# A change to a kernel

A Trainium2 kernel in raw Bass. Each change is traced through the code before it is run; then its result is given, and at the end why.

## The inputs

From the reference program:

~~~python
kernel_name = 'mk_adaln_d1_jaxref_r8_867e32'
_drawn_inputs = setup_inputs
def setup_inputs(seed: int=0):
    np.random.seed(seed)
    _w = jnp.asarray
    def _L0_attn_setup():
        import jax, jax.numpy as jnp
        import numpy as np
        import math
        D_MODEL = 128
        NUM_HEADS = 16
        D_K = D_MODEL // NUM_HEADS
        B, S = (2, 256)
        def _linear_weight(key, out_f, in_f):
            return jax.random.normal(key, (out_f, in_f), jnp.float32) * math.sqrt(2.0 / in_f)
        key = jax.random.key(seed)
        ks = jax.random.split(key, 5)
        x = jax.random.normal(ks[0], (B, S, D_MODEL), jnp.float32)
        return {'x': x, 'Wq': _linear_weight(ks[1], D_MODEL, D_MODEL), 'bq': jnp.zeros((D_MODEL,), jnp.float32), 'Wk': _linear_weight(ks[2], D_MODEL, D_MODEL), 'bk': jnp.zeros((D_MODEL,), jnp.float32), 'Wv': _linear_weight(ks[3], D_MODEL, D_MODEL), 'bv': jnp.zeros((D_MODEL,), jnp.float32), 'Wo': _linear_weight(ks[4], D_MODEL, D_MODEL), 'bo': jnp.zeros((D_MODEL,), jnp.float32)}
    _L0_attn_in = _L0_attn_setup()
    def _L0_ffn_setup():
        import jax, jax.numpy as jnp
        import numpy as np
        B, T, E = (2, 256, 128)
        NEXP, TOPK, INTER = (8, 2, 176)
        key = jax.random.key(seed)
        ks = jax.random.split(key, 5)
        s = 0.02
        return {'x': jax.random.normal(ks[0], (B, T, E), dtype=jnp.float32), 'gate_w': jax.random.normal(ks[1], (NEXP, E), dtype=jnp.float32) * s, 'wg': jax.random.normal(ks[2], (NEXP, INTER, E), dtype=jnp.float32) * s, 'wu': jax.random.normal(ks[3], (NEXP, INTER, E), dtype=jnp.float32) * s, 'wd': jax.random.normal(ks[4], (NEXP, E, INTER), dtype=jnp.float32) * s}
    _L0_ffn_in = _L0_ffn_setup()
    _L0_c = _w((lambda *s: np.random.randn(*s).astype(np.float32) * 0.05)(16, 128))
    _L0_wmod = _w((lambda *s: np.random.randn(*s).astype(np.float32) * 0.05)(128, 6 * 128) * 128 ** (-0.5))
    _d = {'L0_attn_x': _L0_attn_in['x'], 'L0_attn_Wq': _L0_attn_in['Wq'], 'L0_attn_bq': _L0_attn_in['bq'], 'L0_attn_Wk': _L0_attn_in['Wk'], 'L0_attn_bk': _L0_attn_in['bk'], 'L0_attn_Wv': _L0_attn_in['Wv'], 'L0_attn_bv': _L0_attn_in['bv'], 'L0_attn_Wo': _L0_attn_in['Wo'], 'L0_attn_bo': _L0_attn_in['bo'], 'L0_ffn_gate_w': _L0_ffn_in['gate_w'], 'L0_ffn_wg': _L0_ffn_in['wg'], 'L0_ffn_wu': _L0_ffn_in['wu'], 'L0_ffn_wd': _L0_ffn_in['wd'], 'L0_c': _L0_c, 'L0_wmod': _L0_wmod}
    _x0 = _d['L0_attn_x']
    _d['L0_attn_x'] = jax.random.normal(jax.random.fold_in(jax.random.key(seed), 1), (16, 512, 128), dtype=_x0.dtype)
    del _x0
    return _d
def setup_inputs(seed=0):
    import zlib
    import numpy as np
    out = dict(_drawn_inputs(seed))
    spreads = {'L0_attn_bq': (0.0, 0.687),
     'L0_attn_bk': (0.0, 0.8),
     'L0_attn_bv': (0.0, 0.1),
     'L0_attn_bo': (0.0, 0.327)}
    factors = {'L0_ffn_gate_w': 8.0, 'L0_ffn_wg': 8.0, 'L0_ffn_wu': 8.0, 'L0_ffn_wd': 8.0}
    for name, (base, spread) in spreads.items():
        noise = np.random.default_rng([zlib.crc32(name.encode()), seed]).standard_normal(out[name].shape)
        drawn = base * np.exp(spread * noise) if base else spread * noise
        out[name] = jnp.asarray(drawn.astype(out[name].dtype))
    for name, factor in factors.items():
        out[name] = (out[name] * factor).astype(out[name].dtype)
    return out
~~~

## The kernel

This version passes the check below. Parts that the changes do not touch are left out, as marked.

~~~python
import math
from contextlib import ExitStack
import concourse.bass as bass
import numpy as np
from concourse import mybir
F32 = mybir.dt.float32
BF16 = mybir.dt.bfloat16
I32 = mybir.dt.int32
U32 = mybir.dt.uint32
ALU = mybir.AluOpType
ACT = mybir.ActivationFunctionType
AX = mybir.AxisListType
P = 128
NB, S, D = 16, 512, 128
NH, DK = 16, 8
NE, INTER = 8, 176
QT = S // P
NT = NB * QT
HID = NE * INTER
NC = HID // P
HALF = INTER // 2
EPS = 1e-5
SCALE = 1.0 / math.sqrt(DK)
PAIRS = NH // 2
GROUP = 4
NG = NH // GROUP
NS = NB * NG
# ... lines 28 to 30 left out
VW = 32
STACK_DMAS = 18
# ... lines 33 to 39 stand in the diff
FULL = SBB * QT
REGION = FULL + 1
REGIONS = NE + 1
TILES = 2 * SBB * QT + NE
X_ROWS = NSB * REGIONS * REGION * P
XW = D + 2
BLANKS = 2 * NSB * NE
Y_ROWS = 2 * NB * S + BLANKS * P
# ... lines 48 to 61 stand in the diff
        return f(n)
    assert f(n + 4) - f(n + 2) == f(n + 2) - f(n)
# ... lines 64 to 72 left out
    before = i - TURN if i >= TURN else max(j for j in range(last + 1) if j % TURN == i % TURN) - last - 1
    return i % TURN, i - before
def along(eng, sem, f, q, d):
    v = f(q) if d is None else d * (f(q + 1) - f(q)) + f(q)
    if not isinstance(v, int) or v > 0:
        eng.wait_ge(sem, v)
# ... lines 79 to 82 left out
        step = {5: ("h2T", b - 2, NB), 9: ("score", b - 2, NB), 14: ("where", b - 2, NB)}.get(k)
    elif r == 0:
        step = ("shift", s + 1, NS)
    elif r == 1:
        step = ("o", s - 2, NS)
    else:
        step = {3: ("v", b + 1, NB), 6: ("hT", b + 2, NB), 7: ("oT", b - 1, NB), 10: ("y", b - 1, NB),
                11: ("x1", b - 1, NB), 14: ("q", b + 2, NB), 15: ("k", b + 2, NB)}.get(k)
# ... lines 91 to 96 left out
def adaln_block(nc, x, Wq, bq, Wk, bk, Wv, bv, Wo, bo, gate_w, wg, wu, wd, c, wmod,
                ident_c, tri_c, rank_c, slots_c, map_c, place_c, out):
    with ExitStack() as ctx:
        def sb(name, shape, dt=F32):
            return ctx.enter_context(nc.sbuf_tensor(name, shape, dt))
        def sem(name):
            return ctx.enter_context(nc.semaphore(name))
# ... lines 104 to 110 left out
        ident = sb("ident", [P, P])
        identb = sb("identb", [P, P], BF16)
        tri = sb("tri", [P, P])
        ones = sb("ones", [P, P])
        blank = sb("blank", [P, XW - 1 + BLANKS])
        place = sb("place", [P, 2 * QT + BLANKS])
        maps = sb("maps", [1, MAP_N])
# ... lines 118 to 136 left out
        probs = sb("probs", [P, 2, GROUP, QT * S])
# ... lines 138 to 146 left out
        q_st = [[sb(f"q_st{i}_{side}", [P, PAIRS, S], BF16) for side in range(2)] for i in range(2)]
        k_st = [sb(f"k_st{i}", [P, PAIRS, S], BF16) for i in range(2)]
# ... lines 149 to 158 left out
        one = sb("one", [P, 1])
# ... lines 160 to 180 left out
        before = sb("before", [P, 2, NE])
        chosen_n = sb("chosen_n", [P, NE])
# ... lines 183 to 194 stand in the diff
        hid = [part(INTER) for _ in range(2)]
        hid_t = [part(2 * P)[0:HALF] for _ in range(2)]
        y_sum = [part(2 * S) for _ in range(2)]
# ... lines 198 to 220 stand in the diff
        misc_bf = misc.bitcast(BF16)
# ... lines 222 to 250 left out
        exps_done = sem("exps_done")
# ... lines 252 to 257 left out
        x1_stored = sem("x1_stored")
# ... lines 259 to 263 left out
        h2_ready = sem("h2_ready")
# ... lines 265 to 273 stand in the diff
        xt_ready = sem("xt_ready")
        xt_taken = sem("xt_taken")
# ... lines 276 to 278 left out
        hidt_ready = sem("hidt_ready")
# ... lines 280 to 286 stand in the diff
        gates_loaded = sem("gates_loaded")
        last_loaded = [sem(f"last_loaded{i}") for i in range(SBB)]
# ... lines 289 to 292 left out
        SETUP_W, SETUP_GC, SETUP_MOD, SETUP_FFN = 0, 1, 2, 3
        FFN_GROUPS = ([(w, c0, min(4, NC - c0), P) for w in range(2) for c0 in range(0, NC, 4)]
# ... lines 295 to 300 stand in the diff
            def load_const(dst, src):
# ... lines 302 to 349 left out
            def load_x_r(n, d):
                wait(sp, misc_drained, lambda n: at["x1", n - 1] + 1 if n else 0, n, d)
                b = batch_of(n, d)
                sp.dma_start(x_r[:, :, :], x[b].rearrange("(t p) d -> p t d", p=P)).then_inc(xr_loaded, 16)
                sp.dma_start(prm_t[:, :], prm_d[b]).then_inc(xr_loaded, 16)
# ... lines 355 to 391 left out
            def store_x1(n, d):
                wait(sp, misc_drained, lambda n: at["x1", n] + 1, n, d)
                b = batch_of(n, d)
                sp.dma_start(x1_d[b].rearrange("(t p) d -> p t d", p=P), x1_s[:, :, :]).then_inc(x1_stored, 16)
            def load_row(n, d):
                wait(sp, route_step, lambda n: ROUTE_STEPS * (n - 1), n, d)
                b = batch_of(n, d)
                sp.dma_start(row[n % 2][:, :], row_d[bass.ds(b, 1), 0:ROW_G].to_broadcast([P, ROW_G])
                             ).then_inc(row_loaded[n % 2], 16)
            def batch(b, d=None):
                if b + 2 < NB:
                    load_x_a(b + 2, d)
                if 0 <= b < NB:
                    stack_shift(b, 1, d)
                if b + 1 < NB:
                    store_parts(1, b + 1, d)
                    load_stacks(b + 1, d)
                if 0 <= b - 1 < NB:
                    load_x_r(b - 1, d)
                if 0 <= b < NB:
                    stack_shift(b, 2, d)
                if 0 <= b < NB:
                    stack_shift(b, 3, d)
                if b + 1 < NB:
                    stack_shift(b + 1, 0, d)
                if 0 <= b - 1 < NB:
                    store_x1(b - 1, d)
                    load_row(b - 1, d)
                if b + 2 < NB:
                    store_parts(0, b + 2, d)
# ... lines 422 to 426 left out
            for i in range(NSB):
                for e in range(NE):
                    r0 = ((i * REGIONS + NE) * REGION + e) * P
                    n = (NSB + i) * NE + e
                    sp.dma_start(xs_d[r0:r0 + P, :], blank[:, n:n + XW]).then_inc(blank_stored, 16)
# ... lines 432 to 439 stand in the diff
                    skip_runtime_bounds_check_because="a place within its expert's region, or behind its last row")[1]
            def fill(i):
                for e in range(0, NE, 4):
                    n = NE * i + e
                    for j, r0 in enumerate(values(fill_row[:, n:n + 4], X_ROWS - P)):
                        sp.dma_start(xs_d[bass.ds(r0, P), :], blank[:, n + j:n + j + XW]).then_inc(filled, 16)
            def load_tile(m, q, d, row):
                along(sp, y_stored[m % SLOTS], lambda q: 16 * ((PAIR * q + m) // SLOTS), q, d)
                sp.dma_start(x_in[m % SLOTS], xs_d[bass.ds(row, P), :]).then_inc(x_loaded[m % SLOTS], 16)
# ... lines 449 to 453 left out
            def load_sums(j, q, d):
# ... lines 455 to 460 left out
                sp.dma_start(gate_l[j], row_d[bass.ds(b, 1), ROW_G:ROW_N].to_broadcast([P, D])).then_inc(sums_loaded[j], 16)
            def store_out(j, q, d):
                along(sp, sum_step[j], lambda q: 6 * (q - LAG + 1), q, d)
                n = 2 * (q - LAG) + j
                b = n if d is None else d * 2 + n
# ... lines 466 to 498 stand in the diff
                sp.dma_start(by_tile(x1_last[i]), x1_d[NB - SBB + i].rearrange("(t p) d -> p t d", p=P)
                             ).then_inc(last_loaded[i], 16)
            pair(NPAIR - 1)
            for m in range(SLOTS):
                sp.wait_ge(y_stored[m], 16 * NTILE // SLOTS)
# ... lines 504 to 515 left out
        def _(pe):
# ... lines 517 to 545 left out
            def misc_step(kind, n, g, d):
# ... lines 547 to 585 left out
                elif kind == "where":
# ... lines 587 to 592 left out
                    mm = pe.matmul(misc[:, 0:QT * NE], ones[:, :], before[:, 0:1, :].to_broadcast([P, QT, NE]),
                                   start=False, stop=True)
                mm.then_inc(misc_filled, 1)
            def misc_steps(b, k, end, d):
                step = misc_at(b, k, end)
                if step:
                    kind, n = step
                    if kind in ("shift", "o"):
# ... lines 601 to 608 stand in the diff
                    side, j = hh % 2, 2 * g + hh // 2
                    hs, gs, bs = hh ^ 1, (g + 2) % NG, b + (g + 2) // NG
                    side_s, js = hs % 2, 2 * gs + hs // 2
                    for t in range(QT):
                        if exps:
                            if hh == 0 and t == 0:
                                wait(pe, shift_stacked, lambda b: 64 * (NG * b + g + 1), b, d)
                            bank, ago = turn(QT * k + t)
# ... lines 617 to 628 left out
                    if 0 <= s - 1 < NS:
# ... lines 630 to 635 left out
                        for i in range(GROUP):
                            mm = pe.matmul(ps[VW * i:VW * (i + 1), PV_BANK, :], v_aug[bp % 2][:, hh, GROUP * gp + i, :],
                                           probs[:, gp % 2, i, S * hh:S * (hh + 1)], start=(hh == 0), stop=(hh == QT - 1))
# ... lines 639 to 644 stand in the diff
            for b in range(-1, FIRST):
                batch(b)
# ... lines 647 to 662 stand in the diff
                for i, w in enumerate((wg_t, wu_t)):
                    mm = pe.matmul(ps[:, GU_BANK + m % 2, INTER * i:INTER * (i + 1)], x_t[m % 2],
                                   w[:, :, :].rearrange("p c h -> p (c h)")[:, bass.ds(e * INTER, INTER)],
                                   start=True, stop=True)
                mm.then_inc(gu_ready, 1)
            def turn_hidden(m, q, d):
# ... lines 669 to 675 stand in the diff
                along(pe, hidt_taken, lambda q: PAIR * q + m + 1, q, d)
                along(pe, y_taken, lambda q: PAIR * q + m - 1, q, d)
                for i in range(2):
                    mm = pe.matmul(ps[:, Y_BANK + m % 2, 0:D], hid_t[m % 2][:, P * i:P * (i + 1)],
# ... lines 680 to 682 left out
            def pair(q, d=None):
                experts = {}
                def read_experts(m, back=0):
                    place_q = slice(q - back, q - back + 1) if d is None else bass.ds(d + (q - back), 1)
                    experts.update(zip(range(m - back * PAIR, min(m + 4, PAIR) - back * PAIR), nc.values_load_multi_w_load_instructions(
                        tile_expert[:, place_q, m:m + 4].rearrange("p q m -> p (q m)"),
                        engines=[mybir.EngineType.PE], min_val=0, max_val=NE - 1,
                        skip_runtime_bounds_check_because="a count of at most NE experts, limited to NE - 1")[1]))
                if PAIR * q < NTILE:
                    read_experts(0)
                for m in range(PAIR):
                    i = PAIR * q + m
                    if i + 1 < NTILE:
                        turn_rows(m + 1, q, d)
                    if i < NTILE:
                        up(m, q, d, experts[m])
                        if m % 4 == 2 and m + 2 < PAIR:
                            read_experts(m + 2)
                    if m == 0 and i:
                        read_experts((PAIR - 2) // 4 * 4, 1)
                    if 0 <= i - 1 < NTILE:
# ... lines 704 to 713 stand in the diff
        def _(act):
# ... lines 715 to 719 left out
            bank = ps[:, SETUP_W % 2, :]
# ... lines 721 to 746 left out
            def misc_drain(kind, n, d):
# ... lines 748 to 761 left out
                elif kind == "y":
# ... lines 763 to 770 stand in the diff
                        if hh == 0 and t == 2 and 0 <= s - 2 < NS:
# ... lines 772 to 774 left out
                            act.copy(o_aug[g % 2][:, :], ps[:, PV_BANK, :]).then_inc(pv_taken, 1)
# ... lines 776 to 779 left out
                        step = misc_at(b, k, 0)
                        if t == 1 and step and step[0] == "h2T":
                            misc_drain(*step, d)
                    if k == 13 and 0 <= b - 2 < NB:
                        wait(act, route_step, lambda b: ROUTE_STEPS * (b - 2) + 13, b, d)
                        act.activation(odds[:, 0, :], top[:, 3, :], ACT.Exp).then_inc(odds_ready, 1)
                    if 2 <= k < 2 + QT and b + 2 < NB:
                        normalise(b + 2, d, [k - 2])
# ... lines 788 to 793 stand in the diff
            misc_drain("k", 0, None)
            for b in range(-1, FIRST):
                batch(b)
# ... lines 797 to 811 stand in the diff
                        act.activation(silu[m % 2], ps[:, GU_BANK + m % 2, 0:INTER], ACT.Silu).then_inc(silu_done, 1)
                    if 0 <= i - 2 < NTILE:
                        along(act, y_ready, lambda q: PAIR * q + m - 1, q, d)
# ... lines 815 to 825 stand in the diff
        def _(dve):
            steps = [0]
            def settled(ins):
                steps[0] += 1
                ins.then_inc(dve_step, 1)
                dve.wait_ge(dve_step, steps[0])
# ... lines 832 to 963 left out
            def norm_step(i, n, d):
# ... lines 965 to 969 left out
                else:
# ... lines 971 to 975 left out
                    elif i % 3 == 2:
                        ins = dve.scalar_tensor_tensor(t, y, -0.5, y, ALU.mult, ALU.mult)
                    elif i % 3 == 0:
                        ins = dve.tensor_tensor(t, t, v, ALU.mult)
                    else:
                        ins = dve.scalar_tensor_tensor(y, t, 1.5, y, ALU.add, ALU.mult)
# ... lines 982 to 984 left out
            NORM_AT = [54 + i for i in range(LN_STEPS)]
            ROUTER_AT = ([BATCH_TILES + 38 + i for i in range(14)]
                         + [BATCH_TILES + 58 + i for i in range(13)])
            def later_steps(b, spot, d):
                for lag in (1, 2, 3):
                    n, place = b - lag, BATCH_TILES * (lag - 1) + spot
                    if 0 <= n < NB:
                        if place in NORM_AT:
# ... lines 993 to 1000 stand in the diff
                    for t in range(QT):
# ... lines 1002 to 1023 left out
                    if looks and hh == GROUP - 1:
# ... lines 1025 to 1029 left out
                        dve.tensor_scalar(high, m, -1.0, None, ALU.mult).then_inc(shift_high, 1)
                        wait(dve, shift_high, lambda b: NG * b + g + 3, b, d)
                        dve.scalar_tensor_tensor(low, m, -1.0, high, ALU.mult, ALU.subtract).then_inc(shift_ready, 1)
                    step = misc_at(b, k, 1)
                    if step and step[0] in ("shift", "o"):
# ... lines 1035 to 1086 stand in the diff
            def sum_part(j, i, q, d):
# ... lines 1088 to 1094 left out
                if op == 0:
                    ins = dve.tensor_tensor(y, y, y_sum[j][:, S + half * S // 2:S + (half + 1) * S // 2], ALU.add)
                elif op == 1:
                    ins = gated(y, gate_l[j])
                else:
                    ins = dve.tensor_tensor(y, y, x1_l[j][:, own], ALU.add)
                ins.then_inc(sum_step[j], 1)
            SUM_AT = [PAIR - 8, PAIR - 7]
            def pair(q, d=None):
                for m in range(PAIR):
                    i = PAIR * q + m
# ... lines 1106 to 1124 stand in the diff
            pair(NPAIR)
# ... lines 1126 to 1135 left out
        def _(pool):
# ... lines 1137 to 1163 left out
            def second_norm(n, d):
                rstd, nmr = (ln2[:, v, :].unsqueeze(2).to_broadcast([P, QT, D]) for v in (1, 2))
                scale, shift_by = (row[n % 2][:, c0:c0 + D].unsqueeze(1).to_broadcast([P, QT, D]) for c0 in (ROW_C, ROW_S))
                to, again = (h2[n % 2][:, v, :, 0:D] for v in range(2))
                wait(pool, row_loaded[n % 2], lambda n: 16 * (n // 2 + 1), n, d)
                wait(pool, route_step, lambda n: ROUTE_STEPS * n, n, d)
                wait(pool, ln_step, lambda n: LN_STEPS * (n + 1), n, d)
                pool.tensor_tensor(to, x1_s[:, :, :], rstd, ALU.mult).then_inc(ln2_step, 1)
                wait(pool, ln2_step, lambda n: 3 * n + 1, n, d)
                pool.tensor_tensor(to, to, nmr, ALU.add).then_inc(ln2_step, 1)
                wait(pool, ln2_step, lambda n: 3 * n + 2, n, d)
                pool.tensor_tensor(to, to, scale, ALU.mult).then_inc(ln2_step, 1)
# ... lines 1176 to 1185 stand in the diff
                if 0 <= b - 2 < NB:
                    second_norm(b - 2, d)
                if 0 <= b - 3 < NB:
                    scatter(b - 3, d)
                if b + 2 < NB:
                    split("q", b + 2, d)
                    split("k", b + 2, d)
            split("q", 0, None)
            split("k", 0, None)
            for b in range(-1, FIRST):
                batch(b)
# ... lines 1197 to 1214 stand in the diff
def shape_constants():
# ... lines 1216 to 1218 left out
    slots = np.zeros((NB, 2 + NE), f32)
# ... lines 1220 to 1229 stand in the diff
            "rank_c": np.ascontiguousarray(rank), "slots_c": slots, "map_c": maps.astype(f32)[None, :], "place_c": place.astype(f32)}
# ... lines 1231 to 1242 left out
~~~

## The check

Each version is built for the chip and then run in the instruction-level simulator with its race detector on. The run must end, and the outputs must be finite and agree with the reference within bounds. A version can fail by a data race, a semaphore race, a deadlock, NaN or inf, wrong values, a read of memory that it has not written, or a refusal by the build. The simulator fills memory that was never written with NaN and refuses most reads of bytes that still belong to an earlier tile.

## Change 1, to the kernel above

~~~diff
--- before.py
+++ after.py
@@ -33,7 +33,7 @@
 PRM = 12
 RSTD, NMR, CA, SA, GA, GABO = 0, 4, 8, 9, 10, 11
 ST_BANK, S_BANK, PV_BANK, MISC_BANK = 0, 3, 6, 7
-XT_BANK, GU_BANK, HT_BANK, Y_BANK = 0, 2, 4, 6
+XT_BANK, GU_BANK, HT_BANK, Y_BANK = 0, 1, 3, 4
 TURN = 3
 SBB = 8
 NSB = NB // SBB
@@ -48,14 +48,18 @@
 NTILE = NSB * TILES
 PAIR = 2 * TILES // SBB
 NPAIR = NTILE // PAIR
-SLOTS = 9
-AHEAD = 4
+SLOTS = 18
+AHEAD = 7
 LAG = SBB // 2
 PADDED = -(-PAIR // 4) * 4
 ROW_C, ROW_S, ROW_KEEP, ROW_AT, ROW_BASE, ROW_G = (sum((D, D, 1, 1, NE)[:i]) for i in range(6))
 ROW_N = ROW_G + D
-MAP_TILE, MAP_TRI, MAP_THR, MAP_BASE, MAP_FILL, MAP_N = (sum((TILES, NE * NE, FULL, NTILE, NSB * NE)[:i]) for i in range(6))
+MAP_TILE, MAP_TRI, MAP_THR, MAP_FILL, MAP_N = (sum((TILES, NE * NE, FULL, NSB * NE)[:i]) for i in range(5))
+MAP_STEPS = 14
 ROOT_SEED = float(0x5F3759DF)
+LATE = [(NB, k) for k in range(GROUP, NH)] + [(NB + 1, k) for k in range(NH)] + [(NB + 2, k) for k in range(2)]
+LATE_PAIRS = 2
+MAP_BURST = 3
 LN_STEPS, ROUTE_STEPS = 12, 25
 def lin(f, n, d):
     if d is None:
@@ -183,12 +187,13 @@
         chosen_all = sb("chosen_all", [P, NB, NE])
         rows_f = sb("rows_f", [P, 2 * QT])
         rows_o = sb("rows_o", [P, 2 * QT], U32)
-        spare = probs[:, :, :, :].rearrange("p a b s -> p (a b s)")
-        taken = [0]
-        def part(n):
-            taken[0] += n
-            return spare[:, taken[0] - n:taken[0]]
-        x_in = [part(XW) for _ in range(SLOTS)]
+        def parts(area):
+            taken = [0]
+            def part(n):
+                taken[0] += n
+                return area[:, taken[0] - n:taken[0]]
+            return part
+        part = parts(probs[:, :, :, :].rearrange("p a b s -> p (a b s)"))
         y_out = [part(D) for _ in range(SLOTS)]
         x_t = [part(P) for _ in range(2)]
         silu = [part(INTER) for _ in range(2)]
@@ -198,23 +203,24 @@
         x1_l = [part(S) for _ in range(2)]
         gate_l = [part(D) for _ in range(2)]
         gate_last = part(SBB * D)
-        y_last = [q_st[i // 4][i // 2 % 2][:, :, :].rearrange("p j s -> p (j s)").bitcast(F32)[:, 2 * S * (i % 2):2 * S * (i % 2 + 1)]
-                  for i in range(SBB)]
-        x1_last = [k_st[i // 4][:, :, :].rearrange("p j s -> p (j s)").bitcast(F32)[:, S * (i % 4):S * (i % 4 + 1)]
-                   for i in range(SBB)]
-        counts = part(NSB * NE).rearrange("p (s e) -> p s e", e=NE)
-        needs = part(NSB * NE * FULL)[0:1]
-        need = part(NSB * NE)[0:1]
-        uptos = part(NSB * NE * NE)[0:1]
-        upto = part(NSB * NE)[0:1]
-        done = part(NSB * TILES * NE)[0:1]
-        owner = part(NTILE)[0:1]
-        start = part(NTILE + PADDED)[0:1]
-        taken[0] += -taken[0] % 4
-        first_row = part(8)[0:1].bitcast(I32)
+        x1_last = [part(S) for _ in range(SBB)]
+        y_last = [part(2 * S) for _ in range(SBB // 2)]
+        def stack(st):
+            return st[:, :, :].rearrange("p j s -> p (j s)").bitcast(F32)
+        x_in = [stack((q_st[0][0], k_st[0])[i % 2])[:, XW * (i // 2):XW * (i // 2 + 1)] for i in range(SLOTS)]
+        part = parts(stack(q_st[0][1]))
         tile_row = part(NPAIR * PADDED)[0:1].bitcast(I32).rearrange("p (q m) -> p q m", m=PADDED)
         tile_expert = part(NPAIR * PADDED)[0:1].bitcast(I32).rearrange("p (q m) -> p q m", m=PADDED)
         fill_row = part(NSB * NE)[0:1].bitcast(I32)
+        counts = part(NE)
+        needs = part(NE * FULL)[0:1].rearrange("p (e k) -> p e k", k=FULL)
+        need = part(NE)[0:1]
+        uptos = part(NE * NE)[0:1].rearrange("p (e f) -> p e f", f=NE)
+        upto = part(NE)[0:1]
+        done = part(TILES * NE)[0:1].rearrange("p (i e) -> p i e", e=NE)
+        owner = part(TILES)[0:1]
+        start = part(TILES)[0:1]
+        y_last = y_last + [stack(q_st[1][i // 2])[:, 2 * S * (i % 2):2 * S * (i % 2 + 1)] for i in range(SBB - len(y_last))]
         gone = sb("gone", [P, 1])
         ps = ctx.enter_context(nc.psum_tensor("ps", [P, 8, S], F32))
         misc = ps[:, MISC_BANK, :]
@@ -265,9 +271,8 @@
         route_step = sem("route_step")
         odds_ready = sem("odds_ready")
         scattered = sem("scattered")
-        counts_ready = sem("counts_ready")
         counts_summed = sem("counts_summed")
-        map_ready = sem("map_ready")
+        map_step = sem("map_step")
         filled = sem("filled")
         x_loaded = [sem(f"x_loaded{i}") for i in range(SLOTS)]
         y_stored = [sem(f"y_stored{i}") for i in range(SLOTS)]
@@ -280,7 +285,6 @@
         hidt_taken = sem("hidt_taken")
         y_ready = sem("y_ready")
         y_taken = sem("y_taken")
-        gone_step = sem("gone_step")
         sums_loaded = [sem(f"sums_loaded{i}") for i in range(2)]
         sum_step = [sem(f"sum_step{i}") for i in range(2)]
         out_stored = [sem(f"out_stored{i}") for i in range(2)]
@@ -295,6 +299,7 @@
                       + [(2, c0, 4, HALF) for c0 in range(0, 2 * NE, 4)])
         N_SETUP = SETUP_FFN + len(FFN_GROUPS)
         FIRST, LOOP = 4, (NB - 6) // 2
+        MAP_AT, COUNT_BANK = 9, S_BANK
         block = ctx.enter_context(nc.Block())
         @block.sync
         def _(sp):
@@ -432,8 +437,10 @@
             with sp.Fori(0, LOOP) as d:
                 batch(FIRST, d)
                 batch(FIRST + 1, d)
-            for b in range(FIRST + 2 * LOOP, NB + 3):
+            for b in range(FIRST + 2 * LOOP, NB):
                 batch(b)
+            load_x_r(NB - 1, None)
+            load_row(NB - 1, None)
             def values(table, high):
                 return nc.values_load_multi_w_load_instructions(
                     table, engines=[mybir.EngineType.SP], min_val=0, max_val=high,
@@ -466,33 +473,42 @@
                 sp.dma_start(out[b].rearrange("(t p) d -> p t d", p=P), by_tile(y_sum[j][:, 0:S])).then_inc(out_stored[j], 16)
             def pair(q, d=None):
                 for m in range(PAIR):
-                    if m % 4 == 0:
-                        place_q = slice(q, q + 1) if d is None else bass.ds(d + q, 1)
-                        rows = values(tile_row[:, place_q, m:m + 4].rearrange("p q m -> p (q m)"), X_ROWS - P)
+                    ahead, on = (m + AHEAD) % PAIR, (m + AHEAD) // PAIR
+                    if PAIR * q + m + AHEAD < NTILE:
+                        if m == 0 or ahead % 4 == 0:
+                            rows = rows_of(q + on, ahead // 4 * 4, d)
+                        load_tile(m + AHEAD, q, d, rows[ahead % 4])
+                    if (q, m) == STORE_X1_AT:
+                        store_x1(NB - 1, None)
                     if q >= LAG and m in LOAD_AT:
                         load_sums(LOAD_AT.index(m), q, d)
-                    if PAIR * q + m + AHEAD < NTILE:
-                        load_tile(m + AHEAD, q, d, rows[m % 4])
                     if q >= LAG and m >= PAIR - 2:
                         store_out(m - (PAIR - 2), q, d)
+            def rows_of(q, m, d):
+                place_q = slice(q, q + 1) if d is None else bass.ds(d + q, 1)
+                return values(tile_row[:, place_q, m:m + 4].rearrange("p q m -> p (q m)"), X_ROWS - P)
             LOAD_AT = [SLOTS - AHEAD, SLOTS - AHEAD + 1]
-            sp.wait_ge(map_ready, 1)
-            fill(0)
-            rows = values(first_row[:, 0:4], X_ROWS - P) + values(first_row[:, 4:8], X_ROWS - P)
+            STORE_X1_AT = divmod(LATE.index((NB, 11)) + 2, PAIR)
+            def open_superblock(i):
+                sp.wait_ge(map_step, MAP_STEPS * (i + 1))
+                fill(i)
+                sp.wait_ge(scattered, 16 * 2 * QT * SBB * (i + 1))
+                sp.wait_ge(filled, 16 * NE * (i + 1))
             sp.wait_ge(blank_stored, 16 * NSB * NE)
-            sp.wait_ge(scattered, 16 * 2 * NT)
-            sp.wait_ge(filled, 16 * NE)
+            open_superblock(0)
             for m in range(AHEAD):
-                load_tile(m, 0, None, rows[m])
-            for i in range(1, NSB):
-                fill(i)
-            pair(0)
-            sp.wait_ge(filled, 16 * NSB * NE)
-            with sp.Fori(0, LAG - 1) as d:
-                pair(1, d)
+                if m % 4 == 0:
+                    rows = rows_of(0, m, None)
+                load_tile(m, 0, None, rows[m % 4])
+            for q in range(LATE_PAIRS):
+                pair(q)
+            open_superblock(1)
+            with sp.Fori(0, LAG - LATE_PAIRS) as d:
+                pair(LATE_PAIRS, d)
             pair(LAG)
             with sp.Fori(0, NPAIR - LAG - 2) as d:
                 pair(LAG + 1, d)
+            sp.wait_ge(x1_stored, 16 * NB)
             sp.dma_start(gate_last.rearrange("p (b d) -> p b d", d=D),
                          row_d[NB - SBB:NB, ROW_G:ROW_N].unsqueeze(0).to_broadcast([P, SBB, D])).then_inc(gates_loaded, 16)
             for i in range(SBB):
@@ -601,8 +617,7 @@
                         misc_step(kind, n // NG, n % NG, d)
                     else:
                         misc_step(kind, n, 0, d)
-            def batch(b, d=None):
-                for k in range(NH):
+            def slot(b, k, d=None):
                     g, hh = divmod(k, GROUP)
                     s = NG * b + g
                     exps, looks = 0 <= s < NS, 0 <= s + 2 < NS
@@ -639,6 +654,12 @@
                         if hh == QT - 1:
                             mm.then_inc(pv_ready, 1)
                     misc_steps(b, k, 1, d)
+            def batch(b, d=None):
+                for k in range(NH):
+                    slot(b, k, d)
+            def count_tokens(i, bank):
+                pe.wait_ge(map_step, MAP_STEPS * i + 1)
+                pe.matmul(ps[0:1, bank, 0:NE], ones[:, 0:1], counts, start=True, stop=True).then_inc(counts_summed, 1)
             misc_step("hT", 0, 0, None)
             misc_step("q", 0, 0, None)
             misc_step("k", 0, 0, None)
@@ -647,16 +668,20 @@
             with pe.Fori(0, LOOP) as d:
                 batch(FIRST, d)
                 batch(FIRST + 1, d)
-            for b in range(FIRST + 2 * LOOP, NB + 3):
+            for b in range(FIRST + 2 * LOOP, NB - 1):
                 batch(b)
-            pe.wait_ge(counts_ready, 1)
-            pe.matmul(ps[0:1, 0, 0:NSB * NE], ones[:, 0:1], counts.rearrange("p s e -> p (s e)"), start=True, stop=True
-                      ).then_inc(counts_summed, 1)
-            pe.wait_ge(map_ready, 1)
+            for k in range(NH):
+                slot(NB - 1, k)
+                if k == MAP_AT:
+                    count_tokens(0, COUNT_BANK)
+            for k in range(GROUP):
+                slot(NB, k)
+            pe.wait_ge(map_step, MAP_STEPS)
+            pe.wait_ge(exps_done, QT * NH * NB)
             def turn_rows(m, q, d):
                 along(pe, x_loaded[m % SLOTS], lambda q: 16 * ((PAIR * q + m) // SLOTS + 1), q, d)
                 along(pe, xt_taken, lambda q: PAIR * q + m - 1, q, d)
-                pe.transpose(ps[:, XT_BANK + m % 2, 0:P], x_in[m % SLOTS][:, 0:D], ident[:, :]).then_inc(xt_ready, 1)
+                pe.transpose(ps[:, XT_BANK, P * (m % 2):P * (m % 2 + 1)], x_in[m % SLOTS][:, 0:D], ident[:, :]).then_inc(xt_ready, 1)
             def up(m, q, d, e):
                 along(pe, xt_taken, lambda q: PAIR * q + m + 1, q, d)
                 along(pe, hid_ready, lambda q: PAIR * q + m - 1, q, d)
@@ -669,7 +694,7 @@
                 along(pe, hid_ready, lambda q: PAIR * q + m + 1, q, d)
                 along(pe, hidt_taken, lambda q: PAIR * q + m - 1, q, d)
                 for i in range(2):
-                    mm = pe.transpose(ps[0:HALF, HT_BANK + m % 2, P * i:P * (i + 1)], hid[m % 2][:, HALF * i:HALF * (i + 1)],
+                    mm = pe.transpose(ps[0:HALF, HT_BANK, P * (2 * (m % 2) + i):P * (2 * (m % 2) + i + 1)], hid[m % 2][:, HALF * i:HALF * (i + 1)],
                                       ident[:, :])
                 mm.then_inc(hidt_ready, 1)
             def down(m, q, d, e):
@@ -704,10 +729,18 @@
                         turn_hidden(m - 1, q, d)
                     if 0 <= i - 2 < NTILE:
                         down(m - 2, q, d, experts[m - 2])
+                    if i < len(LATE):
+                        slot(*LATE[i])
+                    elif i == len(LATE):
+                        count_tokens(NSB - 1, MISC_BANK)
             turn_rows(0, 0, None)
-            pair(0)
-            with pe.Fori(0, NPAIR - 2) as d:
-                pair(1, d)
+            for q in range(LATE_PAIRS):
+                pair(q)
+            with pe.Fori(0, LAG - LATE_PAIRS) as d:
+                pair(LATE_PAIRS, d)
+            pe.wait_ge(map_step, MAP_STEPS * NSB)
+            with pe.Fori(0, NPAIR - LAG - 1) as d:
+                pair(LAG, d)
             pair(NPAIR - 1)
             pair(NPAIR)
         @block.scalar
@@ -763,8 +796,7 @@
                     wait(act, xr_loaded, lambda n: 32 * (n + 1), n, d)
                     ins = act.activation(z[:, :], misc, ACT.Identity, scale=prm_t[:, GA:GA + 1], bias=prm_t[:, GABO:GABO + 1])
                 ins.then_inc(misc_drained, 1)
-            def batch(b, d=None):
-                for k in range(NH):
+            def slot(b, k, d=None):
                     g, hh = divmod(k, GROUP)
                     s = NG * b + g
                     for t in range(QT):
@@ -788,6 +820,9 @@
                     step = misc_at(b, k, 1)
                     if step and step[0] in ("hT", "q", "k", "v", "oT", "y"):
                         misc_drain(*step, d)
+            def batch(b, d=None):
+                for k in range(NH):
+                    slot(b, k, d)
             normalise(0, None, range(QT))
             misc_drain("hT", 0, None)
             misc_drain("q", 0, None)
@@ -797,15 +832,17 @@
             with act.Fori(0, LOOP) as d:
                 batch(FIRST, d)
                 batch(FIRST + 1, d)
-            for b in range(FIRST + 2 * LOOP, NB + 3):
+            for b in range(FIRST + 2 * LOOP, NB):
                 batch(b)
+            for k in range(GROUP):
+                slot(NB, k)
             def pair(q, d=None):
                 for m in range(PAIR):
                     i = PAIR * q + m
                     if i + 1 < NTILE:
                         along(act, xt_ready, lambda q: PAIR * q + m + 2, q, d)
                         along(act, gu_ready, lambda q: PAIR * q + m, q, d)
-                        act.copy(x_t[(m + 1) % 2], ps[:, XT_BANK + (m + 1) % 2, 0:P]).then_inc(xt_taken, 1)
+                        act.copy(x_t[(m + 1) % 2], ps[:, XT_BANK, P * ((m + 1) % 2):P * ((m + 1) % 2 + 1)]).then_inc(xt_taken, 1)
                     if i < NTILE:
                         along(act, gu_ready, lambda q: PAIR * q + m + 1, q, d)
                         along(act, hid_ready, lambda q: PAIR * q + m - 1, q, d)
@@ -815,11 +852,14 @@
                         along(act, y_stored[(m - 2) % SLOTS], lambda q: 16 * ((PAIR * q + m - 2) // SLOTS), q, d)
                         act.activation(y_out[(m - 2) % SLOTS], ps[:, Y_BANK + m % 2, 0:D], ACT.Identity,
                                        scale=x_in[(m - 2) % SLOTS][:, D:D + 1]).then_inc(y_taken, 1)
+                    if i < len(LATE):
+                        slot(*LATE[i])
             act.wait_ge(xt_ready, 1)
             act.copy(x_t[0], ps[:, XT_BANK, 0:P]).then_inc(xt_taken, 1)
-            pair(0)
-            with act.Fori(0, NPAIR - 2) as d:
-                pair(1, d)
+            for q in range(LATE_PAIRS):
+                pair(q)
+            with act.Fori(0, NPAIR - LATE_PAIRS - 1) as d:
+                pair(LATE_PAIRS, d)
             pair(NPAIR - 1)
             pair(NPAIR)
         @block.vector
@@ -993,8 +1033,7 @@
                             norm_step(NORM_AT.index(place), n, d)
                         if place in ROUTER_AT:
                             router_step(ROUTER_AT.index(place), n, d)
-            def batch(b, d=None):
-                for k in range(NH):
+            def slot(b, k, d=None):
                     g, hh = divmod(k, GROUP)
                     s = NG * b + g
                     looks = 0 <= s + 2 < NS
@@ -1035,52 +1074,66 @@
                         misc_drain(step[0], step[1] // NG, step[1] % NG, d)
                     elif step and step[0] == "x1":
                         misc_drain(step[0], step[1], 0, d)
+            def batch(b, d=None):
+                for k in range(NH):
+                    slot(b, k, d)
+            def make_map(s, i, bank):
+                count = ps[0:1, bank, 0:NE]
+                if i == 0:
+                    dve.wait_ge(route_step, ROUTE_STEPS * SBB * (s + 1))
+                    ins = dve.tensor_reduce(counts, chosen_all[:, SBB * s:SBB * (s + 1), :].rearrange("p b e -> p e b"), AX.X, ALU.add)
+                else:
+                    dve.wait_ge(map_step, MAP_STEPS * s + i)
+                if i == 1:
+                    dve.wait_ge(counts_summed, s + 1)
+                    ins = dve.tensor_tensor(needs, count.unsqueeze(2).to_broadcast([1, NE, FULL]),
+                                            maps[:, MAP_THR:MAP_FILL].unsqueeze(1).to_broadcast([1, NE, FULL]), ALU.is_gt)
+                elif i == 2:
+                    ins = dve.tensor_reduce(need, needs, AX.X, ALU.add)
+                elif i == 3:
+                    ins = dve.tensor_tensor(uptos, need.unsqueeze(1).to_broadcast([1, NE, NE]),
+                                            maps[:, MAP_TRI:MAP_THR].rearrange("p (e f) -> p e f", f=NE), ALU.mult)
+                elif i == 4:
+                    ins = dve.tensor_reduce(upto, uptos, AX.X, ALU.add)
+                elif i == 5:
+                    ins = dve.tensor_tensor(done, upto.unsqueeze(1).to_broadcast([1, TILES, NE]),
+                                            maps[:, MAP_TILE:MAP_TRI].unsqueeze(2).to_broadcast([1, TILES, NE]), ALU.is_le)
+                elif i == 6:
+                    ins = dve.tensor_reduce(owner, done, AX.X, ALU.add)
+                elif i == 7:
+                    ins = dve.tensor_tensor(done, done, need.unsqueeze(1).to_broadcast([1, TILES, NE]), ALU.mult)
+                elif i == 8:
+                    ins = dve.tensor_reduce(start, done, AX.X, ALU.add)
+                elif i == 9:
+                    ins = dve.tensor_tensor(start, maps[:, MAP_TILE:MAP_TRI], start, ALU.subtract)
+                elif i == 10:
+                    ins = dve.scalar_tensor_tensor(start, owner, float(REGION), start, ALU.mult, ALU.add)
+                elif i in (11, 12):
+                    table, v, ops = ((tile_row, start, (float(s * REGIONS * REGION), float(P), ALU.add, ALU.mult)),
+                                     (tile_expert, owner, (float(NE - 1), None, ALU.min)))[i - 11]
+                    ins = dve.tensor_scalar(table[:, LAG * s:LAG * (s + 1), 0:PAIR], v.rearrange("p (q m) -> p q m", m=PAIR), *ops)
+                elif i == 13:
+                    ins = dve.tensor_tensor(fill_row[:, NE * s:NE * (s + 1)], count,
+                                            maps[:, MAP_FILL + NE * s:MAP_FILL + NE * (s + 1)], ALU.add)
+                ins.then_inc(map_step, 1)
             for b in range(-1, FIRST):
                 batch(b)
             with dve.Fori(0, LOOP) as d:
                 batch(FIRST, d)
                 batch(FIRST + 1, d)
-            for b in range(FIRST + 2 * LOOP, NB + 3):
+            for b in range(FIRST + 2 * LOOP, NB - 1):
                 batch(b)
-            dve.wait_ge(route_step, ROUTE_STEPS * NB)
-            dve.tensor_reduce(counts, chosen_all[:, :, :].rearrange("p (s b) e -> p s e b", b=SBB), AX.X, ALU.add).then_inc(counts_ready, 1)
-            dve.wait_ge(counts_summed, 1)
-            count = ps[0:1, 0, 0:NSB * NE]
-            settled(dve.tensor_tensor(needs.rearrange("p (r k) -> p r k", k=FULL),
-                                      count.unsqueeze(2).to_broadcast([1, NSB * NE, FULL]),
-                                      maps[:, MAP_THR:MAP_THR + FULL].unsqueeze(1).to_broadcast([1, NSB * NE, FULL]), ALU.is_gt))
-            settled(dve.tensor_reduce(need, needs.rearrange("p (r k) -> p r k", k=FULL), AX.X, ALU.add))
-            by_expert = need.rearrange("p (s e) -> p s e", e=NE)
-            for i in range(NSB):
-                ins = dve.tensor_tensor(uptos.rearrange("p (s e f) -> p s e f", e=NE, f=NE)[:, i],
-                                        by_expert[:, i:i + 1, :].to_broadcast([1, NE, NE]),
-                                        maps[:, MAP_TRI:MAP_THR].rearrange("p (e f) -> p e f", f=NE), ALU.mult)
-            settled(ins)
-            settled(dve.tensor_reduce(upto, uptos.rearrange("p (r f) -> p r f", f=NE), AX.X, ALU.add))
-            done_of = done.rearrange("p (s i e) -> p s i e", i=TILES, e=NE)
-            for i in range(NSB):
-                ins = dve.tensor_tensor(done_of[:, i], upto[:, NE * i:NE * (i + 1)].unsqueeze(1).to_broadcast([1, TILES, NE]),
-                                        maps[:, MAP_TILE:MAP_TRI].unsqueeze(2).to_broadcast([1, TILES, NE]), ALU.is_le)
-            settled(ins)
-            settled(dve.tensor_reduce(owner, done.rearrange("p (i e) -> p i e", e=NE), AX.X, ALU.add))
-            for i in range(NSB):
-                ins = dve.tensor_tensor(done_of[:, i], done_of[:, i],
-                                        by_expert[:, i:i + 1, :].to_broadcast([1, TILES, NE]), ALU.mult)
-            settled(ins)
-            dve.memset(start[:, NTILE:], 0.0)
-            settled(dve.tensor_reduce(start[:, 0:NTILE], done.rearrange("p (i e) -> p i e", e=NE), AX.X, ALU.add))
-            rows = start[:, 0:NTILE]
-            settled(dve.tensor_tensor(rows, maps[:, MAP_BASE:MAP_FILL], rows, ALU.subtract))
-            settled(dve.scalar_tensor_tensor(rows, owner, float(REGION), rows, ALU.mult, ALU.add))
-            dve.tensor_scalar(first_row, start[:, 0:8], float(P), None, ALU.mult)
-            dve.tensor_scalar(tile_row[:, :, 0:PAIR], start[:, AHEAD:AHEAD + NTILE].rearrange("p (q m) -> p q m", m=PAIR),
-                              float(P), None, ALU.mult)
-            dve.tensor_scalar(tile_expert[:, :, 0:PAIR], owner.rearrange("p (q m) -> p q m", m=PAIR), float(NE - 1), None, ALU.min)
-            for table in (tile_row, tile_expert):
-                if PADDED > PAIR:
-                    dve.memset(table[:, :, PAIR:], 0)
-            settled(dve.tensor_tensor(fill_row, count, maps[:, MAP_FILL:MAP_N], ALU.add))
-            dve.tensor_scalar(gone[:, :], one[:, :], 1.0, None, ALU.mult).then_inc(map_ready, 1)
+            for k in range(NH):
+                slot(NB - 1, k)
+                if k == MAP_AT:
+                    for table in (tile_row, tile_expert):
+                        settled(dve.memset(table[:, :, :], 0))
+                    make_map(0, 0, COUNT_BANK)
+                for i in range(1 + MAP_BURST * (k - MAP_AT - 1), 1 + MAP_BURST * (k - MAP_AT)):
+                    if 0 < i < MAP_STEPS:
+                        make_map(0, i, COUNT_BANK)
+            for k in range(GROUP):
+                slot(NB, k)
             def gated(y, gate):
                 y, n = y.rearrange("p (t d) -> p t d", d=D), y.shape[1] // D
                 return dve.tensor_tensor(y, y, gate.unsqueeze(1).to_broadcast([P, n, D]), ALU.mult)
@@ -1106,19 +1159,28 @@
                     if 0 <= i - 1 < NTILE:
                         along(dve, hidt_ready, lambda q: PAIR * q + m, q, d)
                         along(dve, y_ready, lambda q: PAIR * q + m - 2, q, d)
-                        dve.tensor_copy(hid_t[(m - 1) % 2], ps[0:HALF, HT_BANK + (m - 1) % 2, 0:2 * P]).then_inc(hidt_taken, 1)
+                        dve.tensor_copy(hid_t[(m - 1) % 2], ps[0:HALF, HT_BANK, 2 * P * ((m - 1) % 2):2 * P * ((m - 1) % 2 + 1)]).then_inc(hidt_taken, 1)
                     if i < NTILE:
                         along(dve, silu_done, lambda q: PAIR * q + m + 1, q, d)
                         along(dve, hidt_ready, lambda q: PAIR * q + m - 1, q, d)
                         dve.tensor_tensor(hid[m % 2], silu[m % 2], ps[:, GU_BANK + m % 2, INTER:2 * INTER], ALU.mult
                                           ).then_inc(hid_ready, 1)
+                    late = i - len(LATE)
+                    if late < 0:
+                        slot(*LATE[i])
+                    elif late == 0:
+                        make_map(NSB - 1, 0, MISC_BANK)
+                    elif q < LATE_PAIRS:
+                        for step in range(1 + MAP_BURST * (late - 1), min(1 + MAP_BURST * late, MAP_STEPS)):
+                            make_map(NSB - 1, step, MISC_BANK)
                     if LAG <= q < NPAIR:
                         for j in range(2):
                             if 0 <= m - SUM_AT[j] < 6:
                                 sum_part(j, m - SUM_AT[j], q, d)
-            pair(0)
-            with dve.Fori(0, LAG - 1) as d:
-                pair(1, d)
+            for q in range(LATE_PAIRS):
+                pair(q)
+            with dve.Fori(0, LAG - LATE_PAIRS) as d:
+                pair(LATE_PAIRS, d)
             with dve.Fori(0, NPAIR - LAG - 1) as d:
                 pair(LAG, d)
             pair(NPAIR - 1)
@@ -1176,10 +1238,10 @@
                 wait(pool, ln2_step, lambda n: 3 * n + 3, n, d)
                 pool.tensor_tensor(again, to, shift_by, ALU.add)
                 pool.tensor_tensor(to, to, shift_by, ALU.add).then_inc(h2_ready, 1)
-            def scatter(n, d):
+            def scatter(n, d, choices=range(2 * QT)):
                 if n == NB - 1:
                     pool.wait_ge(route_step, ROUTE_STEPS * NB)
-                for v in range(2 * QT):
+                for v in choices:
                     pool.indirect_dma_start(xs_d, bass.IndirectOffsetOnAxis(ap=rows_o[:, v:v + 1], axis=0),
                                             h2[n % 2][:, v // QT, v % QT, :], None).then_inc(scattered, 16)
             def batch(b, d=None):
@@ -1197,18 +1259,28 @@
             with pool.Fori(0, LOOP) as d:
                 batch(FIRST, d)
                 batch(FIRST + 1, d)
-            for b in range(FIRST + 2 * LOOP, NB + 3):
+            for b in range(FIRST + 2 * LOOP, NB + 1):
                 batch(b)
             def pair(q, d=None):
                 for m in range(PAIR):
-                    along(pool, gone_step, lambda q: PAIR * q + m, q, d)
-                    along(pool, y_taken, lambda q: PAIR * q + m + 1, q, d)
-                    pool.tensor_tensor(gone[:, :], one[:, :], one[:, :], ALU.mult).then_inc(gone_step, 1)
+                    i = PAIR * q + m
+                    if i == NORM_AT:
+                        second_norm(NB - 1, None)
+                    for n, first in ((NB - 2, NORM_AT + 2), (NB - 1, len(LATE))):
+                        if 0 <= i - first < 2 * QT:
+                            scatter(n, None, [i - first])
+                    if d is None:
+                        pool.wait_ge(y_taken, i + 1)
+                    else:
+                        along(pool, y_taken, lambda q: PAIR * q + m + 1, q, d)
+                        pool.tensor_tensor(gone[:, :], one[:, :], one[:, :], ALU.mult)
                     pool.indirect_dma_start(ys_d, bass.IndirectOffsetOnAxis(ap=x_in[m % SLOTS][:, D + 1:XW].bitcast(U32), axis=0),
                                             y_out[m % SLOTS], None).then_inc(y_stored[m % SLOTS], 16)
-            pair(0)
-            with pool.Fori(0, NPAIR - 2) as d:
-                pair(1, d)
+            NORM_AT = LATE.index((NB + 1, 0)) - 2
+            for q in range(LATE_PAIRS):
+                pair(q)
+            with pool.Fori(0, NPAIR - LATE_PAIRS - 1) as d:
+                pair(LATE_PAIRS, d)
             pair(NPAIR - 1)
 _INS = ["L0_attn_x", "L0_attn_Wq", "L0_attn_bq", "L0_attn_Wk", "L0_attn_bk", "L0_attn_Wv", "L0_attn_bv",
         "L0_attn_Wo", "L0_attn_bo", "L0_ffn_gate_w", "L0_ffn_wg", "L0_ffn_wu", "L0_ffn_wd", "L0_c", "L0_wmod"]
@@ -1220,10 +1292,8 @@
     slots[:, 0] = (batches + 1) % SBB != 0
     slots[:, 1] = batches * S
     slots[:, 2:] = ((batches // SBB)[:, None] * REGIONS + np.arange(NE)[None, :]) * REGION * P
-    tiles = np.arange(NTILE)
     regions = (np.arange(NSB)[:, None] * REGIONS + np.arange(NE)[None, :]).reshape(-1) * REGION * P
-    maps = np.concatenate([np.arange(TILES), np.tril(np.ones((NE, NE))).reshape(-1), np.arange(FULL) * P,
-                           tiles // TILES * REGIONS * REGION + tiles % TILES, regions])
+    maps = np.concatenate([np.arange(TILES), np.tril(np.ones((NE, NE))).reshape(-1), np.arange(FULL) * P, regions])
     place = np.arange(P)[:, None] + np.concatenate([np.arange(QT) * P, NB * S + np.arange(QT) * P,
                                                     2 * NB * S + np.arange(BLANKS) * P])[None, :]
     return {"ident_c": np.eye(P, dtype=f32), "tri_c": np.triu(np.ones((P, P), f32), 1),
~~~

### Trace

**1. The diff, hunk by hunk.**
- Banks: XT 0, GU 1–2, HT 3, Y 4–5. XT and HT shrink from two banks to one.
- SLOTS 18, AHEAD 7. New LATE list, LATE_PAIRS 2, MAP_STEPS 14, MAP_BURST 3. MAP_BASE leaves the map.
- Buffers: `x_in` moves to q_st[0][0] and k_st[0]; the map tables to q_st[0][1]; `y_last` to probs and q_st[1]; `x1_last` to probs.
- Semaphores: `map_step` replaces `map_ready` and `counts_ready`; `gone_step` goes.
- SP: batches stop at NB-1, superblocks are opened one by one, `store_x1(15)` moves into `pair`.
- PE, ACT, DVE: `batch` is split into `slot`, and late slots run inside `pair`.
- Pool: `second_norm(15)`, `scatter(14)` and `scatter(15)` move into `pair`.
- Host constants: the base rows leave `map_c`.

**2. Constants.** TILES = 2·8·4+8 = 72, NTILE = 144, PAIR = 18, NPAIR = 8, LAG = 4. LATE has 12+16+2 = 30 entries, so `LATE_PAIRS` covers i = 0..35.

**3. Areas and tables.** q_st and k_st hold 8·512 bf16 = 2048 fp32 per partition. Nine tiles of 130 take 1170, which fits. `tile_row` and `tile_expert` are zeroed through `settled`, then filled by steps 11 and 12, and SP and PE wait for `MAP_STEPS` before reading. The 18-column writes leave columns 18–19 of each 20 at zero, which is in range for the reads of four.

**4. Map 0 and bank 3.** Does `COUNT_BANK = S_BANK` overwrite live scores at (15, 9)? There g = 2 and s = 62, so `looks` (s+2 < 64) is false from k = 8 on. The PE waits `map_step` 1, which DVE posts after its earlier slots. Steps 1–13 fall at k = 10..14. `turn_hidden`'s first write to bank 3 comes after the PE's `wait_ge(map_step, MAP_STEPS)`. The exact bank line of the looks is left out, but nothing printed conflicts.

**5. Late slots against FFN banks.** From (16, 4) on, s ≥ 65, so `exps` and `looks` are false and the slots use PV 6 and misc 7. Before FFN, `pe.wait_ge(exps_done, QT * NH * NB)` frees banks 0–2. Banks 0–5 are FFN's alone. Map 1 uses misc at i = 30, after the last late slot.

**6. Bank 0 shared by two tiles.** Formerly tile parity chose the bank; now `ps[:, XT_BANK, P * (m % 2):...]` chooses only columns. Which waits separate the PE's transpose of tile t from ACT's copy of tile t−1? `turn_rows(t)` waits `xt_taken` ≥ t−1, which proves the copies of tiles 0..t−2 only.

Take t = 6. In iteration 4 the PE issues `turn_rows(5)`, `up(4)` with `xt_taken` ≥ 5 (tiles 0–4), `turn_hidden(3)` with `hid_ready` ≥ 4, and `down(2)` with `hidt_taken` ≥ 3 and `y_taken` ≥ 2. Iteration 5 then issues `turn_rows(6)` with `xt_taken` ≥ 5.

ACT copies tile 5 in its own iteration 4, after `xt_ready` ≥ 6 and `gu_ready` ≥ 4. None of the PE's printed FFN waits requires that copy: `hid_ready` 4 needs only the silu of tile 3, in ACT's iteration 3. So the ACT read of bank 0 and the PE write of bank 0 are unordered, on all partitions. The Trainium skill's PSUM page states that a TensorE write and a ScalarE read of one bank and quadrant collide even at disjoint columns. Late slots may add waits at some tiles, but at i ≥ 30 none remain, and the pattern is the same (t = 40: wait 39, tile 39's copy uncovered).

**7. Bank 3 shared likewise.** `turn_hidden(m)` waits `hid_ready` ≥ m+1. DVE issues the copy of `hid_t` m−1 before the multiply giving that increment, and the skill calls DVE strict FIFO. The multiply's completion therefore covers the copy, so HT is ordered where XT is not.

**8. GU and Y.** Both retain two banks. `up(m)` waits `hid_ready` ≥ m−1, so DVE's read of tile m−2 is done. `down(m)` waits `y_taken` ≥ m−1. These close.

**9. Moved Pool work.** `scatter(14)` starts at NORM_AT+2 = 12, so i = 12..19, all in static pairs. `scatter(15)` starts at `len(LATE)` = 30, so choices 0–5 go out at i = 30..35. Choices 6 and 7 need i = 36, 37. Where are those emitted? `pair(LATE_PAIRS, d)` is traced once with q = 2, where i = 36..53, and the test `0 <= i - first < 2 * QT` does not look at d. The scatters of choices 6 and 7 therefore land in the body of `pool.Fori(0, NPAIR - LATE_PAIRS - 1)`, which runs five times.

Trip d = 0 supplies the needed 128th scatter; trips 1–4 write the same 256 batch-15 rows of `xs_d` again. Data are equal, since h2[1] and `rows_o` are not rewritten later by printed lines. But SP loads superblock 1's tiles (72..143) from `xs_d` from about i = 65 on. The last wait on `scattered` is `open_superblock(1)` at 2048, met by trip 0. Nothing after it orders all of the repeat writes with `load_tile`'s reads: the loads of tiles 76..89, for example, wait on `y_stored` only for the stores of tiles 58..71, which Pool issues before trip 2's repeats at i = 72, 73, and Pool's waits before those repeats do not cover these loads. Where those tiles hold batch-15 rows, this is an unordered DRAM write and read.

**10. Does SP hang at `open_superblock(1)`?** SP has loaded through tile 42. Choice 7 at i = 37 needs `y_taken` ≥ 37, which tiles up to 38 allow. It does not hang. Trip 1's extras come after `y_taken` 54, so after SP passed the wait; they cannot meet it early.

**11. The 1024 wait.** `open_superblock(0)` waits for 64 scatters while later batches add to the same semaphore. It is exact only if each batch's scatter starts after all earlier ones landed; the lines that guard `rows_o` reuse are left out, so nothing is claimed here.

**12. Other counts.** Router places reach BATCH_TILES+70; with BATCH_TILES = 64 (its line is left out), lag 3 ends at spot 6, so (18, 1) suffices. `load_tile` of tile 18 waits `y_stored` ≥ 16, one store of the slot. `store_x1(15)` at i = 9 follows (16, 11), which is LATE index 7. DVE's map 1 steps end at i = 35, inside static pairs, unlike the scatter.

**13. Weighing.** Two unordered pairs stand: PE write against ACT read in PSUM bank 0 from the early FFN tiles, and the repeated `xs_d` scatters against SP loads in the Pool loop. Both are races by the printed waits; the bank one is met first, the DRAM one holds even if columns are compared by bytes. Values would likely stay right, and no deadlock was found. The forecast is a data race.

Verdict before the run: it fails with a data race (chance of passing: 6 in 100).

### Result

The version failed with a data race.

~~~text
PsumBankConflict: PSUM bank conflict (core 0): PE WRITE(ps) and the earlier Activation READ(ps) both use PSUM bank 0, partitions 0-31, and nothing orders them: the earlier instruction is Activation instruction #1295 and engine PE is only synchronized with Activation instructions through #1294.
Prior Instruction I-11564 : ACT TensorCopy wait:S[xt_ready]>=1 out=[dt.float32@probs_set+2304:[[16384, 128], [1, 128]]] in=[dt.float32@ps_set:[[4096, 128], [1, 128]]]  update:S[xt_taken]++1
Current Instruction I-5841 :  PE Matmult wait:S[x_loaded1]>=16 out=[dt.float32@ps_set+128:[[4096, 128], [1, 128]]] in=[dt.float32@ident_set:[[128, 128], [1, 128]], dt.float32@k_st0_set:[[2048, 128], [1, 128]]] start_tensor_calc=True stop_tensor_calc=True is_transpose=True tile_size=(128, 128) tile_position=(0, 0)  update:S[xt_ready]++1
~~~

## Trying a fix

Step 6 found the reported fault, in tile 1: PE Matmult I-5841 waits x_loaded1, while Activation #1295, I-11564, still reads bank 0 for tile 0; `m - 1` demands no copy. Step 9 found the loop's repeated scatters, mended too by starting at tile 28.

~~~diff
--- before.py
+++ after.py
@@ -681,5 +681,5 @@
             def turn_rows(m, q, d):
                 along(pe, x_loaded[m % SLOTS], lambda q: 16 * ((PAIR * q + m) // SLOTS + 1), q, d)
-                along(pe, xt_taken, lambda q: PAIR * q + m - 1, q, d)
+                along(pe, xt_taken, lambda q: PAIR * q + m, q, d)
                 pe.transpose(ps[:, XT_BANK, P * (m % 2):P * (m % 2 + 1)], x_in[m % SLOTS][:, 0:D], ident[:, :]).then_inc(xt_ready, 1)
             def up(m, q, d, e):
@@ -1267,5 +1267,5 @@
                     if i == NORM_AT:
                         second_norm(NB - 1, None)
-                    for n, first in ((NB - 2, NORM_AT + 2), (NB - 1, len(LATE))):
+                    for n, first in ((NB - 2, NORM_AT + 2), (NB - 1, PAIR * LATE_PAIRS - 2 * QT)):
                         if 0 <= i - first < 2 * QT:
                             scatter(n, None, [i - first])
~~~

Each transpose now waits for every earlier copy out of bank 0, which `up` requires right afterwards anyway. Batch 15's eight scatters fall at tiles 28 to 35, in static pairs. Pool then waits at tile 28 for routing in DVE's iteration 29; the tiles needed until then reuse slots stored earlier, so no cycle appears. The unguarded rewrites of `gone` and the left-out guards of the late slots may hide another race, so passing is only somewhat likelier than failing. Chance of passing: 57 in 100.

The patched version failed with a data race.

~~~text
RaceCondition: Single-core race (core 0)
WRITE(gone) without proper synchronization with prior op WRITE(gone) which is Pool instruction #392, but this WRITE is only synchronized with Pool instructions through #349.
Prior Instruction I-16681 :  PL TensorTensor wait:S[y_taken]>=R[Pool_tmp_16678] out=[dt.float32@gone_set:[[1, 128], [1, 1]]] in=[dt.float32@one_set:[[1, 128], [1, 1]], dt.float32@one_set:[[1, 128], [1, 1]]] op=AluOpType.mult 
Current Instruction I-16688 :  PL TensorTensor wait:S[y_taken]>=R[Pool_tmp_16685] out=[dt.float32@gone_set:[[1, 128], [1, 1]]] in=[dt.float32@one_set:[[1, 128], [1, 1]], dt.float32@one_set:[[1, 128], [1, 1]]] op=AluOpType.mult 
~~~

### A second try, on top of the first

The first fault, the conflict in bank 0, is gone; another that it hid now shows. Pool instruction #392, I-16681, and I-16688 both write `gone`, and Pool is synchronized only through #349. Both carry register waits on `y_taken`, so they come from the `else` branch in the Pool loop, one write per tile. `y_taken` counts ACT's reads of the Y banks and says nothing of Pool's preceding multiply. Issue order alone is not completion here. The kernel before the change counted these writes with `gone_step`; the change removed that semaphore, its wait and its increment. Each looped write needs a wait for all earlier ones: none in trip 0 at m = 0, then PAIR * (q - LATE_PAIRS) + m. Static pairs write no `gone`, so they must not count. No other printed Pool line in the tile loop rewrites a buffer this way.

~~~diff
--- before.py
+++ after.py
@@ -286,4 +286,5 @@
         y_ready = sem("y_ready")
         y_taken = sem("y_taken")
+        gone_step = sem("gone_step")
         sums_loaded = [sem(f"sums_loaded{i}") for i in range(2)]
         sum_step = [sem(f"sum_step{i}") for i in range(2)]
@@ -1273,6 +1274,7 @@
                         pool.wait_ge(y_taken, i + 1)
                     else:
+                        along(pool, gone_step, lambda q: PAIR * (q - LATE_PAIRS) + m, q, d)
                         along(pool, y_taken, lambda q: PAIR * q + m + 1, q, d)
-                        pool.tensor_tensor(gone[:, :], one[:, :], one[:, :], ALU.mult)
+                        pool.tensor_tensor(gone[:, :], one[:, :], one[:, :], ALU.mult).then_inc(gone_step, 1)
                     pool.indirect_dma_start(ys_d, bass.IndirectOffsetOnAxis(ap=x_in[m % SLOTS][:, D + 1:XW].bitcast(U32), axis=0),
                                             y_out[m % SLOTS], None).then_inc(y_stored[m % SLOTS], 16)
~~~

Trip d at place m waits for 18 * d + m increments, exactly the looped writes before it, since the loop starts at q = 2 and only looped tiles increment. The first wait is for zero and passes. Each wait names Pool's own finished work, so it adds no cycle. One more semaphore is needed, which the earlier kernel also had among more of them. A fault in the later pairs or the final loads of superblock 1 could still be hidden. Chance of passing: 77 in 100.

The patched version passed the check.

The run confirms both orders: no bank conflict and no race on `gone` remain. It was not run on a chip. The patch cures both faults. Every printed write of `gone` in the loop stores the same product of `one` with itself, and no printed line reads `gone`, so no wrong value from that second race is shown. The scatter hunk was never tested alone, so it is unproven. Starting at tile 28 holds the stores of tiles 28 and 29 behind routing; two choices a tile from i = 30 would also stay static. That routing ends in iteration 29 rests on the left-out BATCH_TILES. False in the last forecast: "among more of them"; `SLOTS = 9` gave the earlier kernel fewer semaphores.

## Why change 1 failed

The rule comes from the Trainium skill's PSUM page and the first message: two engines may not be in one bank and quadrant at once. The page measured TensorE writes against ScalarE reads colliding even at disjoint columns, so on a chip an overlap can raise the collision error and spoil the read; no chip run is shown. Before the change, `XT_BANK + m % 2` gave neighbouring tiles different banks, so a wait reaching two tiles back was enough.

The second fault's rule comes from its message: two Pool writes of the same bytes need a wait that covers the first one's completion, or an explicit drain, between them, even though one engine issues both. `gone_step` gave that before the change.

The trace in hindsight. Step 6 decided it: the stale `xt_taken` bound with one shared bank. Its example was t = 6; the message reports the same gap at t = 1, where the wait is 0.

False in step 6: "`y_taken` ≥ 2" for `down(2)`; `PAIR * q + m - 1` gives 1. The conclusion stands. False in step 10: "tiles up to 38" is one short, since `down(36)` comes after `turn_rows(39)` in the PE's iteration 38; SP has loaded through tile 42, so its conclusion stands too.

Step 13's "Two unordered pairs stand" misses a third, the successive writes of `gone` in the Pool loop. Step 1 had listed that `gone_step` goes, but no step followed it up.

Step 9's fault, repeated scatters of choices 6 and 7 in the Pool loop, was never reported by a run. The patched version lacks it: all eight choices fall at i = 28 to 35, before i = 36.

Too strict in step 11: "exact only if each batch's scatter starts after all earlier ones landed". The first 64 scatters need no order among themselves; it is enough that each later increment is ordered after those 64, or after the wait.

Steps 4, 11 and 12 touched left-out lines; 12 assumed BATCH_TILES = 64.

To carry over. When double-buffered PSUM tiles are merged into one bank and told apart by columns only, recount the producer's waits: together they must cover the other engine's read of the previous tile, not just the one two tiles back. When a semaphore is removed, look for every pair of accesses that it ordered, those of one engine included.
